# A change to a kernel

A Trainium2 kernel in raw Bass. Each change is traced through the code before it is run; then its result is given, and at the end why.

## The inputs

From the reference program:

~~~python
kernel_name = 'mk_decoder_postln_d1_seqx_r4_29a81e'
~~~

The reference program's inputs, by name, type and shape:

~~~text
x: float32 [2, 512, 1024]
pos_BxS: int32 [2, 512]
ctx_1024: float32 [2, 1024, 256]
L0_attn_Wq: float32 [1024, 1024]
L0_attn_bq: float32 [1024]
L0_attn_Wk: float32 [1024, 1024]
L0_attn_bk: float32 [1024]
L0_attn_Wv: float32 [1024, 1024]
L0_attn_bv: float32 [1024]
L0_attn_Wo: float32 [1024, 1024]
L0_attn_bo: float32 [1024]
L0_xattn_attn_read_w: float32 [256, 3, 4]
L0_xattn_attn_read_g: float32 [768]
L0_xattn_attn_read_b: float32 [768]
L0_xattn_qkv_w: float32 [3, 256, 256]
L0_xattn_attn_wod_w: float32 [264, 256]
L0_xattn_attn_wab_w: float32 [112, 256]
L0_xattn_attn_wab_b: float32 [112]
L0_xattn_attn_du_w: float32 [256, 8]
L0_xattn_attn_du_b: float32 [256]
L0_xattn_mlp_read_w: float32 [256, 2, 4]
L0_xattn_mlp_read_g: float32 [512]
L0_xattn_mlp_read_b: float32 [512]
L0_xattn_mlp_wod_w: float32 [264, 1024]
L0_xattn_mlp_wab_w: float32 [112, 1024]
L0_xattn_mlp_wab_b: float32 [112]
L0_xattn_mlp_du_w: float32 [256, 8]
L0_xattn_mlp_du_b: float32 [256]
L0_ffn_w_gate: int32 [2752, 1024]
L0_ffn_s_gate: float32 [2752]
L0_ffn_w_up: int32 [2752, 1024]
L0_ffn_s_up: float32 [2752]
L0_ffn_w_down: int32 [1024, 2752]
L0_ffn_s_down: float32 [1024]
~~~

## The kernel

This version passes the check below. Parts that the changes do not touch are left out, as marked.

~~~python
from contextlib import ExitStack
import numpy as np
import concourse.bass as bass
from concourse import mybir
F32 = mybir.dt.float32
F32R = mybir.dt.float32r
BF16 = mybir.dt.bfloat16
I32 = mybir.dt.int32
ALU = mybir.AluOpType
ACT = mybir.ActivationFunctionType
AX_X = mybir.AxisListType.X
P = 128
TOK = 1024
SEQ = 512
D = 1024
KC = D // P
NT = TOK // P
# ... lines 18 to 24 left out
HID = 256
# ... lines 26 to 29 left out
DR = 8
# ... lines 31 to 38 left out
class Chain:
    def __init__(self, eng, sem, per_turn):
        self.eng, self.sem, self.per_turn, self.start, self.n = eng, sem, per_turn, 0, 0
    def turn(self, i):
        self.start, self.n = i * self.per_turn, 0
    def __call__(self, ins):
        self.n += 1
        ins.then_inc(self.sem, 1)
        self.eng.wait_ge(self.sem, self.start + self.n)
    def full(self):
        assert self.n == self.per_turn, f"{self.n} instructions in a turn, {self.per_turn} said"
# ... lines 50 to 76 left out
    A.T = ps(f"{tag}_T", [P, 2, QB, P], F32)
# ... lines 78 to 106 left out
    def turn(h):
        _, qb, _ = step_of(h)
        pe.wait_ge(A.probs_ready, g * HALVES + h + 1)
        for j2 in range(2):
            m = 2 * h + j2
            if m >= 2:
                s = lifted_by_scalar(m - 2)
                pe.wait_ge(A.lifted_s if s else A.lifted_v,
                           g * (LIFTS_S if s else LIFTS_V) + lifts_until(m - 2, s))
            for kc in range(qb + 1):
                last = pe.transpose(A.T[:, m % 2, kc, :],
                                    A.probs[:, h % P_RING, j2, kc * P:(kc + 1) * P], ident[:, :])
            last.then_inc(A.turned, 1)
# ... lines 120 to 130 left out
        for kc in range(qb + 1):
# ... lines 132 to 173 left out
def attention_vector(dve, A, g, scale, chain, out_hi, out_lo):
    for s in range(HALVES + PV_LAG + 1):
# ... lines 176 to 194 left out
        if A.split_out and s > PV_LAG and (s - PV_LAG - 1) % 2:
            u = (s - PV_LAG - 1) // 2
            dve.wait_ge(A.out_hi, g * UNITS + u + 1)
            at = slice(u * P, (u + 1) * P)
            dve.tensor_tensor(out_lo[:, at], A.O[u % 2][:, 0:P], out_hi[:, at].bitcast(F32),
                              ALU.subtract).then_inc(A.out_lo, 1)
# ... lines 201 to 206 left out
        last = pool.tensor_tensor(p, p, A.inverse[:, h % P_RING, j2:j2 + 1].broadcast_to((P, n)), ALU.mult)
    last.then_inc(A.probs_ready, 1)
def constants(nc, sb, sem):
    C = Constants()
    C.ident = sb("ident", [P, P], F32)
    C.ident_bf = sb("ident_bf", [P, P], BF16)
    C.mask = sb("mask", [P, P], BF16)
    C.half = sb("minus_half", [P, 4], F32)
    C.eps = sb("eps", [P, 4], F32)
    made = sem("constants_made")
    with nc.Block() as block:
        @block.gpsimd
        def _(pool):
            pool.memset(C.ident[:, :], 0.0).then_inc(made, 1)
            pool.memset(C.ident_bf[:, :], 0.0).then_inc(made, 1)
            pool.memset(C.mask[:, :], 0.0).then_inc(made, 1)
            pool.memset(C.half[:, :], -0.5).then_inc(made, 1)
# ... lines 224 to 232 left out
def self_attention(nc, mem, sem, C, X, scratch):
    scale = (D // 32) ** -0.5
    with ExitStack() as ctx:
        sb, ps = mem(ctx)
# ... lines 237 to 243 left out
        Q = Heads(qh=sb("qh", [P, TOK], F32R), ql=sb("ql", [P, TOK], F32R),
# ... lines 245 to 251 left out
        x_loaded = [sem(f"x_loaded{r}") for r in range(2)]
# ... lines 253 to 258 left out
        dve_order, waits_met = sem("sa_dve_order"), sem("sa_pool_waits_met")
        with nc.Block() as block:
            @block.sync
            def _(sp):
                for m in range(3):
                    sp.dma_start(wraw[:, m, 0:D + 1], X["wqkv"][0, m]).then_inc(w_loaded[m], 16)
                for c in range(KC):
                    if c >= 2:
                        sp.wait_ge(x_lo, c - 1)
                    sp.dma_start(xraw[:, c % 2, :], X["xT"][:, c, :]).then_inc(x_loaded[c % 2], 16)
                def group(g, last):
                    if not last:
                        for m in range(3):
                            sp.wait_ge(w_split, 3 * g + m + 1)
                            sp.dma_start(wraw[:, m, 0:D + 1], X["wqkv"][g + 1, m]).then_inc(w_loaded[m], 16)
                    sp.wait_ge(A.out_hi, UNITS * (g + 1))
                    sp.dma_start(scratch["o_hi"][g], oh[:, :].bitcast(F32)).then_inc(stored_hi, 16)
                    sp.wait_ge(A.out_lo, UNITS * (g + 1))
                    sp.dma_start(scratch["o_lo"][g], ol[:, :].bitcast(F32)).then_inc(stored_lo, 16)
# ... lines 278 to 283 left out
            def _(pool):
                def split(m, g):
                    pool.wait_ge(w_loaded[m], 16 * (g + 1))
                    stand(pool, waits_met)
# ... lines 288 to 291 left out
                    pool.tensor_tensor(wl[:, m], raw, wh[:, m].bitcast(F32), ALU.subtract).then_inc(w_split, 1)
# ... lines 293 to 303 left out
            def _(pe):
                pe.wait_ge(x_lo, KC)
                with pe.Fori(0, SELF_GROUPS) as g:
                    for m in range(3):
                        pe.wait_ge(w_split, 3 * g + m + 1)
                        for half in range(2):
                            r = 2 * m + half
                            at = slice(half * SEQ, (half + 1) * SEQ)
# ... lines 312 to 314 left out
                            terms = [(w, x, c) for c in range(KC) for w, x in ((wh, xh), (wl, xh), (wh, xl))]
# ... lines 316 to 331 left out
            def _(act):
                for c in range(KC):
                    act.wait_ge(x_loaded[c % 2], 16 * (c // 2 + 1))
                    act.copy(xh[:, c, :], xraw[:, c % 2, :]).then_inc(x_hi, 1)
                with act.Fori(0, SELF_GROUPS) as g:
                    for r in range(6):
                        m, half = r // 2, r % 2
                        at = slice(half * SEQ, (half + 1) * SEQ)
                        dst = (Q.qh, Q.kh, vt)[m]
# ... lines 341 to 346 left out
            def _(dve):
                for c in range(KC):
                    dve.wait_ge(x_hi, c + 1)
                    dve.tensor_tensor(xl[:, c, :], xraw[:, c % 2, :], xh[:, c, :].bitcast(F32),
                                      ALU.subtract).then_inc(x_lo, 1)
                chain = Chain(dve, dve_order, HALVES)
                with dve.Fori(0, SELF_GROUPS) as g:
                    chain.turn(g)
                    for r in range(4):
                        m, half = r // 2, r % 2
                        at = slice(half * SEQ, (half + 1) * SEQ)
                        hi, lo = ((Q.qh, Q.ql), (Q.kh, Q.kl))[m]
                        dve.wait_ge(proj_hi, 6 * g + r + 1)
                        dve.scalar_tensor_tensor(lo[:, at], banks[r % 2][:, :], bias[:, m:m + 1],
                                                 hi[:, at].bitcast(F32), ALU.add,
                                                 ALU.subtract).then_inc(proj_lo, 1)
                    for r in range(2):
                        dve.wait_ge(v_turned, 2 * g + r + 1)
                        dve.tensor_copy(Q.v[:, 4 * r:4 * r + 4, :], A.T[:, r]).then_inc(v_ready, 1)
                    attention_vector(dve, A, g, scale, chain, oh, ol)
                    chain.full()
                    dve.wait_ge(stored_lo, 16 * (g + 1))
def rope_tables(nc, sb, sem, ctx_sb, X):
    nf = 8
    inv = (np.float32(1.0) / np.float32(10000.0) ** (np.arange(nf, dtype=np.float32) / np.float32(nf))).astype(np.float32)
    turn_parts = (6.28125, 0.0019350051879882812, 3.0199157e-07)
    magic = 12582912.0
    cos, sin = sb("cos", [P, NT, nf], F32), sb("sin", [P, NT, nf], F32)
    pos_i, pos = ctx_sb("pos_i", [P, NT], I32), ctx_sb("pos", [P, NT], F32)
    ang, k = ctx_sb("ang", [P, NT, nf], F32), ctx_sb("k", [P, NT, nf], F32)
    loaded, order, reduced, done = sem("pos_loaded"), sem("rope_order"), sem("rope_reduced"), sem("rope_done")
    with nc.Block() as block:
        @block.sync
        def _(sp):
            sp.dma_start(pos_i[:, :], X["pos"]).then_inc(loaded, 16)
        @block.vector
        def _(dve):
            chain = Chain(dve, order, 0)
            dve.wait_ge(loaded, 16)
            chain(dve.tensor_copy(pos[:, :], pos_i[:, :]))
            for f in range(nf):
                chain(dve.tensor_scalar(ang[:, :, f], pos[:, :], float(inv[f]), None, ALU.mult))
            for table, quarter in ((cos, 0.25), (sin, 0.0)):
                chain(dve.tensor_scalar(k[:, :, :], ang[:, :, :], float(1 / (2 * np.pi)), quarter, ALU.mult, ALU.add))
                chain(dve.tensor_scalar(k[:, :, :], k[:, :, :], magic, None, ALU.add))
                chain(dve.tensor_scalar(k[:, :, :], k[:, :, :], magic, None, ALU.subtract))
                src = ang
                for part in turn_parts:
                    chain(dve.scalar_tensor_tensor(table[:, :, :], k[:, :, :], -part, src[:, :, :], ALU.mult, ALU.add))
                    src = table
                chain(dve.tensor_scalar(table[:, :, :], table[:, :, :], float(2 * np.pi) * quarter, None, ALU.add))
                chain(dve.tensor_scalar(table[:, :, :], table[:, :, :], 3.1415925, -3.1415925, ALU.min, ALU.max))
            dve.sem_inc(reduced, 1)
        @block.scalar
        def _(act):
            act.wait_ge(reduced, 1)
            for t in (cos, sin):
                act.activation(t[:, :, :], t[:, :, :], ACT.Sin).then_inc(done, 1)
            act.wait_ge(done, 2)
    return cos, sin
# ... lines 407 to 417 stand in the diff
        bo = sb("bo", [P, D], F32)
        def two(name, shape, dt):
            return [sb(f"{name}{j}", shape, dt) for j in range(2)]
        oh_t, ol_t = two("oh_t", [P, KC, P], F32R), two("ol_t", [P, KC, P], F32R)
        x_t, x1 = two("x_t", [P, D], F32), two("x1", [P, D], F32)
        xt_t = two("xt_t", [P, KC, P], F32)
        yn, ynt = two("yn", [P, 3 * HID], F32), two("ynt", [P, 6, P], F32)
        qk_pad, v_pad = two("qk_pad", [P, 32, 32], F32), two("v_pad", [P, 16, 32], F32)
        qk_hi, qk_lo = two("qk_hi", [P, 8, P], F32R), two("qk_lo", [P, 8, P], F32R)
        rot = sb("rot", [P, 32, 2, 8], F32)
        rot_cross = sb("rot_cross", [P, 32, 2, 8], F32)
        stats, mv = two("stats", [P, 2, 6], F32), two("mv", [P, 2], F32)
        stats3, mv3 = two("stats3", [P, 3, 6], F32), two("mv3", [P, 2, 3], F32)
        rstd, rstd3 = two("rstd", [P, 1], F32), two("rstd3", [P, 3], F32)
# ... lines 432 to 664 stand in the diff
        slots = [Heads(qh=sb(f"xqh{s}", [P, TOK], F32R), ql=sb(f"xql{s}", [P, TOK], F32R),
                                 kh=sb(f"xkh{s}", [P, TOK], F32R), kl=sb(f"xkl{s}", [P, TOK], F32R),
                                 v=sb(f"xv{s}", [P, NT, P], F32)) for s in range(2)]
        out = sb("y_t", [P, TOK], F32)
        A = attention_buffers(sb, ps, sem, "xa", False)
        loaded = [sem(f"xqkv_loaded{s}") for s in range(2)]
        stored, dve_order = sem("y_stored"), sem("xa_dve_order")
        with nc.Block() as block:
            @block.sync
            def _(sp):
                def load(i, s):
                    g, q = 2 * i + s, slots[s]
                    for dst, src, c in ((q.qh, scratch["qk_hi"], g), (q.ql, scratch["qk_lo"], g),
                                        (q.kh, scratch["qk_hi"], g + 4), (q.kl, scratch["qk_lo"], g + 4)):
                        sp.dma_start(dst[:, :].bitcast(F32), src[c]).then_inc(loaded[s], 16)
                    sp.dma_start(q.v[:, :, :], scratch["v"].rearrange("t p n -> p t n")[:, :, bass.ds(g * P, P)]
                                 ).then_inc(loaded[s], 16)
                def turn(i, last):
                    for s in range(2):
                        g = 2 * i + s
                        sp.wait_ge(A.out_hi, UNITS * (g + 1))
                        sp.dma_start(scratch["y"][g], out[:, :]).then_inc(stored, 16)
                        if not last:
                            load(i + 1, s)
                for s in range(2):
                    load(0, s)
                with sp.Fori(0, X_GROUPS // 2 - 1) as i:
                    turn(i, False)
                turn(X_GROUPS // 2 - 1, True)
                sp.wait_ge(stored, 16 * X_GROUPS)
            @block.tensor
            def _(pe):
                with pe.Fori(0, X_GROUPS // 2) as i:
                    for s in range(2):
                        g = 2 * i + s
                        pe.wait_ge(loaded[s], 80 * (i + 1))
                        attention_tensor(pe, A, slots[s], C.ident, C.mask, C.ident_bf, g)
# ... lines 702 to 723 left out
def cross_write(nc, mem, sem, C, X, scratch):
# ... lines 725 to 728 left out
    with ExitStack() as ctx:
        sb, ps = mem(ctx)
# ... lines 731 to 734 left out
        read_w = sb("read_w2", [P, KC, 64], F32)
        gamma, beta = sb("gamma2", [P, 2 * HID], F32), sb("beta2", [P, 2 * HID], F32)
# ... lines 737 to 739 left out
        y_t, x1, low = some(G, "y_tile", [P, 4, P]), some(G, "x1_tile", [P, D]), some(G, "low", [DR + 1, P])
# ... lines 741 to 749 left out
        yn, ynt = some(G, "yn2", [P, 2 * HID]), some(G, "ynt2", [P, 4, P])
        silu = some(2, "silu", [P, HID])
        stats, mv = some(G, "stats_w", [P, 2, 6]), some(G, "mv_w", [P, 2])
        stats2, mv2 = some(G, "stats_r", [P, 2, 6]), some(G, "mv_r", [P, 2, 2])
        rstd, rstd2 = some(G, "rstd_w", [P, 1]), some(G, "rstd_r", [P, 2])
        T = ps("T4", [P, KC, P], F32)
# ... lines 756 to 767 left out
        E = {n: sem(f"w_{n}") for n in names}
        x2_stored = sem("x2_stored")
        dve_order, pool_order, act_order = sem("w_dve_order"), sem("w_pool_order"), sem("w_act_order")
        waits_met = sem("w_dve_waits_met")
# ... lines 772 to 775 left out
        with nc.Block() as block:
            @block.sync
            def _(sp):
                def load_y(i, j):
                    sp.dma_start(y_t[j][:, :, :], scratch["y"].rearrange("g p t -> p g t")[
                        :, :, bass.ds((G * i + j) * P, P)]).then_inc(y_loaded[j], 16)
                def load_x1(i, j):
                    sp.dma_start(x1[j][:, :], scratch["x1"][G * i + j]).then_inc(x1_loaded[j], 16)
                def turn(i, last):
                    if not last:
                        for j in range(G):
                            sp.wait_ge(F[0]["w_done"], G * i + j + 1)
                            load_y(i + 1, j)
                    for j in range(G):
                        if not last:
                            sp.wait_ge(E["resid_ready"], G * i + j + 1)
                            load_x1(i + 1, j)
                        sp.wait_ge(E["x2_ready"], G * i + j + 1)
                        sp.dma_start(scratch["x2"][G * i + j], h[j][:, :]).then_inc(x2_stored, 16)
                load_y(0, 0)
                for dst, src in ((wod[0][:, :, :], X["wod"][0]), (wlow[0][:, :, :], X["wlow"][0]),
                                 (wab_b[0][:, :], X["wab_b"][0]), (du[0][:, :], X["du"][0])):
                    sp.dma_start(dst, src).then_inc(first_loaded, 16)
# ... lines 799 to 802 left out
                for dst, src in ((read_w[:, :, :], X["read2"]), (gamma[:, :], X["g2"]), (beta[:, :], X["b2"]),
# ... lines 804 to 806 left out
                    sp.dma_start(dst, src).then_inc(rest_loaded, 16)
# ... lines 808 to 810 left out
                sp.wait_ge(x2_stored, 16 * NT)
            @block.tensor
            def _(pe):
# ... lines 814 to 841 left out
                def read(i, j):
                    pe.wait_ge(E["h_lifted"], G * i + j + 1)
                    if j >= 2:
                        pe.wait_ge(E["yn_normed"], G * i + j - 1)
# ... lines 846 to 848 left out
                    last.then_inc(E["read_done"], 1)
                pe.wait_ge(first_loaded, 16 * 4)
                pe.wait_ge(ones_made, G)
                with pe.Fori(0, TURNS) as i:
# ... lines 853 to 864 left out
                    for j in range(G):
                        pe.wait_ge(E["yn_ready"], G * i + j + 1)
                        if j:
                            pe.wait_ge(E["yn_lifted"], G * i + j)
# ... lines 869 to 872 left out
                        for q in range(4):
# ... lines 874 to 876 left out
                            for gu in range(2):
                                for m in range(2):
                                    for kc in range(2):
                                        at = (2 * q + m) * P
# ... lines 881 to 1085 left out
        sb, ps = mem(ctx)
# ... lines 1087 to 1106 left out
        acc_zero, ones_made, waits_met = sem("acc_zero"), sem("ffn_ones_made"), sem("ffn_pe_waits_met")
# ... lines 1108 to 1186 left out
                def turn(i, last):
                    for s in range(2):
                        present = whether_lower(i, s)
                        pe.wait_ge(w_lo, 6 * i + 2 * s + 2)
                        if s == 0:
                            pe.wait_ge(total_read, 3 * i + 1)
                        chosen(present, lambda lower: gate_up_half(i, s, 0, lower))
                        if s == 0:
                            pe.wait_ge(added, NT * i + 1)
                        total_of(i, s + 1)
                        chosen(present, lambda lower: gate_up_half(i, s, 1, lower))
                    present = whether_lower(i, 2)
                    pe.wait_ge(total_read, 3 * (i + 1))
                    chosen(present, lambda lower: [down(i, t, lower) for t in range(4)])
                    if not last:
                        pe.wait_ge(h_ready, 4 * (i + 1))
                        total_of(i + 1, 0)
                    chosen(present, lambda lower: [down(i, t, lower) for t in range(4, NT)])
# ... lines 1205 to 1224 left out
                def turn(i, last):
                    for n in (2, 3):
                        upper(i, n)
                    for n in range(4):
                        s, th = n // 2, n % 2
                        if th == 0:
                            act.wait_ge(s_loaded[s], 16 * (i + 1))
                        act.wait_ge(gu_done, 4 * i + n + 1)
                        act.activation(gate[:, n % 2, :], G[th][:, :], ACT.Silu,
                                       scale=scales[:, s, 0:1]).then_inc(gate_ready, 1)
                        act.wait_ge(h_ready, 4 * i + n + 1)
                        act.copy(hh[:, s, th * SEQ:(th + 1) * SEQ], hf[:, n % 2, :]).then_inc(h_hi, 1)
                        if n == 0:
                            for k in (4, 5):
                                upper(i, k)
                        if n == 2 and not last:
                            for k in (0, 1):
                                upper(i + 1, k)
# ... lines 1243 to 1289 left out
                def turn(i, last):
                    for n in (2, 3):
                        split(i, n)
                    for n in range(4):
                        gated(i, n)
                        if n in (0, 2):
                            read_total(i, 1 + n // 2)
                        gated_lower(i, n)
                        if n == 0:
                            for k in (4, 5):
                                split(i, k)
                        if n == 2 and not last:
                            for k in (0, 1):
                                split(i + 1, k)
                    for t in range(NT):
                        add(i, t)
                        if not last and t == 4:
                            read_total(i + 1, 0)
# ... lines 1308 to 1323 left out
        sb, _ = mem(ctx)
# ... lines 1325 to 1328 left out
        stats, mv = [sb(f"stats_f{j}", [P, 2, 6], F32) for j in range(2)], [sb(f"mv_f{j}", [P, 2], F32) for j in range(2)]
        rstd = [sb(f"rstd_f{j}", [P, 1], F32) for j in range(2)]
        scale_loaded = sem("s_down_loaded")
        x2_loaded = [sem(f"x2_loaded{j}") for j in range(2)]
        scaled, resid, stats_ready, rstd_ready, o_ready, stored = (
            sem(f"f_{n}") for n in ("scaled", "resid", "stats_ready", "rstd_ready", "o_ready", "stored"))
        dve_order, pool_order, waits_met = sem("f_dve_order"), sem("f_pool_order"), sem("f_dve_waits_met")
# ... lines 1336 to 1341 left out
                def turn(i, last):
                    for j in range(2):
                        if not last:
                            sp.wait_ge(resid, 2 * i + j + 1)
                            sp.dma_start(x2[j][:, :], scratch["x2"][2 * i + 2 + j]).then_inc(x2_loaded[j], 16)
                    for j in range(2):
                        sp.wait_ge(o_ready, 2 * i + j + 1)
                        sp.dma_start(out[2 * i + j], o[j][:, :]).then_inc(stored, 16)
# ... lines 1350 to 1388 left out
    scratch = {
        n: nc.dram_tensor(f"scratch_{n}", shape, F32, kind="Internal").ap() for n, shape in (
            ("o_hi", (SELF_GROUPS, P, TOK)), ("o_lo", (SELF_GROUPS, P, TOK)), ("x1", (NT, P, D)),
            ("qk_hi", (8, P, TOK)), ("qk_lo", (8, P, TOK)), ("v", (NT, P, 512)),
            ("y", (X_GROUPS, P, TOK)), ("x2", (NT, P, D)))}
# ... lines 1394 to 1398 left out
        def sem(name):
            taken.append(nc.alloc_semaphore(name=name))
            return taken[-1]
# ... lines 1402 to 1406 left out
        sb, _ = mem(outer)
        C = constants(nc, sb, sem)
# ... lines 1409 to 1466 left out
def kernel(**inputs):
# ... lines 1468 to 1471 left out
    aps = {k: nc.dram_tensor(f"in_{k}", v.shape, mybir.dt.from_np(v.dtype), kind="ExternalInput").ap()
           for k, v in arrays.items()}
    X = dict(aps)
# ... lines 1475 to 1480 left out
~~~

## The check

Each version is built for the chip and then run in the instruction-level simulator with its race detector on. The run must end, and the outputs must be finite and agree with the reference within bounds. A version can fail by a data race, a semaphore race, a deadlock, NaN or inf, wrong values, a read of memory that it has not written, or a refusal by the build. The simulator fills memory that was never written with NaN and refuses most reads of bytes that still belong to an earlier tile.

## Change 1, to the kernel above

~~~diff
--- before.py
+++ after.py
@@ -407,11 +407,21 @@
 def rstd_of(pool, C, out, var, n, order, done):
     order(pool.tensor_tensor(out, var, C.eps[:, 0:n], ALU.add))
     pool.tensor_tensor(out, out, C.half[:, 0:n], ALU.pow).then_inc(done, 1)
+def pipeline(eng, step):
+    LAGS = 3
+    for s in range(LAGS):
+        step(s, s, lambda lag: lag <= s)
+    with eng.Fori(0, (NT - LAGS) // 2) as i:
+        for k in range(2):
+            step(2 * i + LAGS + k, LAGS + k, lambda lag: True)
+    for s in range(LAGS + (NT - LAGS) // 2 * 2, NT + LAGS):
+        step(s, s, lambda lag: 0 <= s - lag < NT)
 def cross_read(nc, mem, sem, C, X, scratch, cos, sin):
     with ExitStack() as ctx:
         sb, ps = mem(ctx)
+        RAW = 3
         woh, wol = sb("woh", [P, KC, D], F32R), sb("wol", [P, KC, D], F32R)
-        woraw = sb("woraw", [P, 2, D], F32)
+        woraw = sb("woraw", [P, RAW, D], F32)
         read_w = sb("read_w", [P, KC, 96], F32)
         qkv_w = sb("qkv_w", [P, 2, 3, HID], F32)
         gamma, beta = sb("gamma", [P, 3 * HID], F32), sb("beta", [P, 3 * HID], F32)
@@ -432,233 +442,249 @@
         Wo, T = ps("Wo", [P, D], F32), ps("T2", [P, KC, P], F32)
         R, QKV = ps("R", [P, 2, SEQ], F32), ps("QKV", [P, 2, SEQ], F32)
         R4 = R[:, :, 0:384].rearrange("p a (c o h) -> p a c o h", c=4, o=3)
-        wo_loaded = [sem(f"wo_loaded{r}") for r in range(2)]
+        wo_loaded = [sem(f"wo_loaded{r}") for r in range(RAW)]
         wo_hi, wo_lo, weights_loaded = sem("wo_hi"), sem("wo_lo"), sem("read_weights_loaded")
         padded = sem("pads_zeroed")
         o_loaded = [sem(f"o_loaded{j}") for j in range(2)]
         x_loaded = [sem(f"x_tile_loaded{j}") for j in range(2)]
         names = ("wo_done", "xb_ready", "stats_ready", "rstd_ready", "x1_ready", "x1_turned", "x1_lifted",
                  "read_done", "stats3_ready", "rstd3_ready", "yn_scaled", "yn_ready", "yn_turned", "yn_lifted",
-                 "qkv_done", "v_copied", "rotated", "qk_turned", "qk_hi_ready", "qk_lo_ready", "resid_done",
+                 "qkv_done", "v_copied", "rotated", "qk_turned", "qk_hi_ready", "resid_done",
                  "yn_normed")
         E = {n: sem(f"r_{n}") for n in names}
-        x1_stored, v_stored, qk_stored = sem("x1_stored"), sem("v_stored"), sem("qk_stored")
-        dve_order, pool_order, waits_met = sem("r_dve_order"), sem("r_pool_order"), sem("r_dve_waits_met")
+        qk_lo_ready, v_stored, qk_stored = sem("r_qk_lo_ready"), sem("v_stored"), sem("qk_stored")
+        x1_stored = sem("x1_stored")
+        crossed, gathered, gathered3 = sem("r_crossed"), sem("r_gathered"), sem("r_gathered3")
+        pool_order, pool_order3, waits_met = sem("r_pool_order"), sem("r_pool_order3"), sem("r_dve_waits_met")
         with nc.Block() as block:
             @block.sync
             def _(sp):
-                for n, (dst, src) in enumerate(((read_w[:, :, :], X["read1"]), (qkv_w[:, :, :, :], X["qkv_w"]),
-                                                (gamma[:, :], X["g1"]), (beta[:, :], X["b1"]), (bo[:, :], X["bo"]))):
-                    sp.dma_start(dst, src).then_inc(weights_loaded, 16)
-                for c in range(KC):
-                    if c >= 2:
-                        sp.wait_ge(wo_lo, c - 1)
-                    sp.dma_start(woraw[:, c % 2, :], X["wo"][:, c, :]).then_inc(wo_loaded[c % 2], 16)
-                def load(i, j):
-                    at = bass.ds((2 * i + j) * P, P)
+                sp.sem_inc(v_stored, 2 * 16)
+                sp.sem_inc(qk_stored, 2 * 32)
+                def load(t, j):
+                    at = bass.ds(t * P, P)
                     sp.dma_start(oh_t[j][:, :, :].bitcast(F32),
                                  scratch["o_hi"].rearrange("g p t -> p g t")[:, :, at]).then_inc(o_loaded[j], 16)
                     sp.dma_start(ol_t[j][:, :, :].bitcast(F32),
                                  scratch["o_lo"].rearrange("g p t -> p g t")[:, :, at]).then_inc(o_loaded[j], 16)
-                    sp.dma_start(x_t[j][:, :], X["x"][2 * i + j]).then_inc(x_loaded[j], 16)
-                def turn(i, last):
-                    for j in range(2):
-                        if not last:
-                            sp.wait_ge(E["wo_done"], 2 * i + j + 1)
-                            sp.wait_ge(E["x1_ready"], 2 * i + j + 1)
-                            load(i + 1, j)
-                    for j in range(2):
-                        sp.wait_ge(E["x1_ready"], 2 * i + j + 1)
-                        sp.dma_start(scratch["x1"][2 * i + j], x1[j][:, :]).then_inc(x1_stored, 16)
-                    for j in range(2):
-                        sp.wait_ge(E["v_copied"], 2 * i + j + 1)
-                        sp.dma_start(scratch["v"][2 * i + j], v_pad[j][:, :, :].rearrange("p a b -> p (a b)")
-                                     ).then_inc(v_stored, 16)
-                    for j in range(2):
-                        at = bass.ds((2 * i + j) * P, P)
-                        for ready, dst, src in ((E["qk_hi_ready"], scratch["qk_hi"], qk_hi), (E["qk_lo_ready"], scratch["qk_lo"], qk_lo)):
-                            sp.wait_ge(ready, 2 * i + j + 1)
+                    sp.dma_start(x_t[j][:, :], X["x"][t]).then_inc(x_loaded[j], 16)
+                def load_wo(c):
+                    sp.dma_start(woraw[:, c % RAW, :], X["wo"][:, c, :]).then_inc(wo_loaded[c % RAW], 16)
+                load_wo(0)
+                load(0, 0)
+                for c in range(1, KC):
+                    if c >= RAW:
+                        sp.wait_ge(wo_lo, c - RAW + 1)
+                    load_wo(c)
+                for dst, src in ((bo[:, :], X["bo"]), (read_w[:, :, :], X["read1"]), (gamma[:, :], X["g1"]),
+                                 (beta[:, :], X["b1"]), (qkv_w[:, :, :, :], X["qkv_w"])):
+                    sp.dma_start(dst, src).then_inc(weights_loaded, 16)
+                def step(s, r, active):
+                    if active(0) and active(-1):
+                        if r >= 1:
+                            sp.wait_ge(E["wo_done"], s)
+                            sp.wait_ge(E["x1_ready"], s)
+                        load(s + 1, (r + 1) % 2)
+                    if active(3):
+                        j = (r - 3) % 2
+                        at = bass.ds((s - 3) * P, P)
+                        for ready, dst, src in ((E["qk_hi_ready"], scratch["qk_hi"], qk_hi),
+                                                (qk_lo_ready, scratch["qk_lo"], qk_lo)):
+                            sp.wait_ge(ready, s - 3 + 1 + (2 if ready is qk_lo_ready else 0))
                             sp.dma_start(dst.rearrange("c p t -> p c t")[:, :, at],
                                          src[j][:, :, :].bitcast(F32)).then_inc(qk_stored, 16)
-                for j in range(2):
-                    load(0, j)
-                with sp.Fori(0, NT // 2 - 1) as i:
-                    turn(i, False)
-                turn(NT // 2 - 1, True)
+                    if active(0):
+                        sp.wait_ge(E["x1_ready"], s + 1)
+                        sp.dma_start(scratch["x1"][s], x1[r % 2][:, :]).then_inc(x1_stored, 16)
+                    if active(2):
+                        sp.wait_ge(E["v_copied"], s - 2 + 1)
+                        sp.dma_start(scratch["v"][s - 2], v_pad[r % 2][:, :, :].rearrange("p a b -> p (a b)")
+                                     ).then_inc(v_stored, 16)
+                pipeline(sp, step)
                 sp.wait_ge(x1_stored, 16 * NT)
-                sp.wait_ge(v_stored, 16 * NT)
-                sp.wait_ge(qk_stored, 32 * NT)
+                sp.wait_ge(v_stored, 16 * NT + 2 * 16)
+                sp.wait_ge(qk_stored, 32 * NT + 2 * 32)
             @block.tensor
             def _(pe):
-                pe.wait_ge(wo_lo, KC)
-                pe.wait_ge(weights_loaded, 80)
-                with pe.Fori(0, NT // 2) as i:
-                    for j in range(2):
-                        pe.wait_ge(o_loaded[j], 32 * (i + 1))
-                        if j:
-                            pe.wait_ge(E["resid_done"], 2 * i + j)
-                        for half in range(2):
-                            at = slice(half * SEQ, (half + 1) * SEQ)
-                            terms = [(o, w, c) for c in range(KC)
-                                     for o, w in ((oh_t[j], woh), (ol_t[j], woh), (oh_t[j], wol))]
-                            for n, (o, w, c) in enumerate(terms):
-                                last = pe.matmul(Wo[:, at], o[:, c, :], w[:, c, at], start=(n == 0),
-                                                 stop=(n == len(terms) - 1))
-                        last.then_inc(E["wo_done"], 1)
-                    for j in range(2):
-                        pe.wait_ge(E["x1_ready"], 2 * i + j + 1)
-                        if j:
-                            pe.wait_ge(E["x1_lifted"], 2 * i + j)
+                def project(s, j, half, part, first):
+                    at = slice(half * SEQ, (half + 1) * SEQ)
+                    for c in range(part * KC // 2, (part + 1) * KC // 2):
+                        if first and half == 0:
+                            pe.wait_ge(wo_lo, c + 1)
+                        for n, (o, w) in enumerate(((oh_t[j], woh), (ol_t[j], woh), (oh_t[j], wol))):
+                            last = pe.matmul(Wo[:, at], o[:, c, :], w[:, c, at], start=(c == 0 and n == 0),
+                                             stop=(c == KC - 1 and n == 2), skip_group_check=True)
+                    return last
+                def step(s, r, active):
+                    if active(0):
+                        pe.wait_ge(o_loaded[r % 2], 16 * (s - r % 2) + 32)
+                        if r >= 1:
+                            pe.wait_ge(E["resid_done"], s)
+                        for part in range(2):
+                            project(s, r % 2, 0, part, r == 0)
+                    if active(3):
+                        pe.wait_ge(E["rotated"], s - 3 + 1)
+                        for c in range(8):
+                            last = pe.transpose(T[:, c, :], qk_pad[(r - 3) % 2][:, 4 * c:4 * c + 4, :].rearrange(
+                                "p a b -> p (a b)"), C.ident[:, :])
+                        last.then_inc(E["qk_turned"], 1)
+                    if active(0):
+                        project(s, r % 2, 1, 0, False)
+                    if active(1):
+                        pe.wait_ge(E["x1_ready"], s - 1 + 1)
+                        pe.wait_ge(qk_lo_ready, s)
                         for c in range(KC):
-                            last = pe.transpose(T[:, c, :], x1[j][:, c * P:(c + 1) * P], C.ident[:, :])
+                            last = pe.transpose(T[:, c, :], x1[(r - 1) % 2][:, c * P:(c + 1) * P], C.ident[:, :])
                         last.then_inc(E["x1_turned"], 1)
-                    for j in range(2):
-                        pe.wait_ge(E["x1_lifted"], 2 * i + j + 1)
-                        if j:
-                            pe.wait_ge(E["yn_normed"], 2 * i + j)
+                    if active(0):
+                        project(s, r % 2, 1, 1, False).then_inc(E["wo_done"], 1)
+                    if active(1):
+                        if r == 1:
+                            pe.wait_ge(weights_loaded, 80)
+                        pe.wait_ge(E["x1_lifted"], s - 1 + 1)
+                        if r >= 2:
+                            pe.wait_ge(E["yn_normed"], s - 1)
                         for c in range(KC):
-                            last = pe.matmul(R[:, c // 4, (c % 4) * 96:(c % 4 + 1) * 96], xt_t[j][:, c, :],
+                            last = pe.matmul(R[:, c // 4, (c % 4) * 96:(c % 4 + 1) * 96], xt_t[(r - 1) % 2][:, c, :],
                                              read_w[:, c, :], start=True, stop=True)
                         last.then_inc(E["read_done"], 1)
-                    for j in range(2):
-                        pe.wait_ge(E["yn_ready"], 2 * i + j + 1)
-                        if j:
-                            pe.wait_ge(E["yn_lifted"], 2 * i + j)
+                    elif active(3):
+                        pe.wait_ge(qk_lo_ready, s)
+                    if active(2):
+                        pe.wait_ge(E["yn_ready"], s - 2 + 1)
                         for c in range(6):
-                            last = pe.transpose(T[:, c, :], yn[j][:, c * P:(c + 1) * P], C.ident[:, :])
+                            last = pe.transpose(T[:, c, :], yn[r % 2][:, c * P:(c + 1) * P], C.ident[:, :])
                         last.then_inc(E["yn_turned"], 1)
-                    for j in range(2):
-                        pe.wait_ge(E["yn_lifted"], 2 * i + j + 1)
-                        if j:
-                            pe.wait_ge(E["rotated"], 2 * i + j)
-                            pe.wait_ge(E["v_copied"], 2 * i + j)
+                        pe.wait_ge(E["yn_lifted"], s - 2 + 1)
+                        if r >= 3:
+                            pe.wait_ge(E["rotated"], s - 2)
+                            pe.wait_ge(E["v_copied"], s - 2)
                         for o in range(3):
                             for kc in range(2):
                                 last = pe.matmul(QKV[:, o // 2, (o % 2) * HID:(o % 2 + 1) * HID],
-                                                 ynt[j][:, 2 * o + kc, :], qkv_w[:, kc, o, :],
+                                                 ynt[r % 2][:, 2 * o + kc, :], qkv_w[:, kc, o, :],
                                                  start=(kc == 0), stop=(kc == 1))
                         last.then_inc(E["qkv_done"], 1)
-                    for j in range(2):
-                        pe.wait_ge(E["rotated"], 2 * i + j + 1)
-                        if j:
-                            pe.wait_ge(E["qk_hi_ready"], 2 * i + j)
-                            pe.wait_ge(E["qk_lo_ready"], 2 * i + j)
-                        for c in range(8):
-                            last = pe.transpose(T[:, c, :], qk_pad[j][:, 4 * c:4 * c + 4, :].rearrange(
-                                "p a b -> p (a b)"), C.ident[:, :])
-                        last.then_inc(E["qk_turned"], 1)
-                    pe.wait_ge(E["qk_hi_ready"], 2 * i + 2)
-                    pe.wait_ge(E["qk_lo_ready"], 2 * i + 2)
+                pipeline(pe, step)
             @block.scalar
             def _(act):
                 for c in range(KC):
-                    act.wait_ge(wo_loaded[c % 2], 16 * (c // 2 + 1))
-                    act.copy(woh[:, c, :], woraw[:, c % 2, :]).then_inc(wo_hi, 1)
+                    act.wait_ge(wo_loaded[c % RAW], 16 * (c // RAW + 1))
+                    act.copy(woh[:, c, :], woraw[:, c % RAW, :]).then_inc(wo_hi, 1)
                 act.wait_ge(padded, 4)
-                with act.Fori(0, NT // 2) as i:
-                    for j in range(2):
-                        act.wait_ge(E["x1_turned"], 2 * i + j + 1)
-                        act.copy(xt_t[j][:, :, :], T[:, :, :]).then_inc(E["x1_lifted"], 1)
-                    for j in range(2):
-                        act.wait_ge(E["yn_turned"], 2 * i + j + 1)
-                        act.copy(ynt[j][:, :, :], T[:, 0:6, :]).then_inc(E["yn_lifted"], 1)
-                    for j in range(2):
-                        act.wait_ge(E["qkv_done"], 2 * i + j + 1)
-                        act.copy(v_pad[j][:, :, 0:16], QKV[:, 1, 0:HID].rearrange("p (h d) -> p h d", h=16)
-                                 ).then_inc(E["v_copied"], 1)
-                    for j in range(2):
-                        act.wait_ge(E["qk_turned"], 2 * i + j + 1)
+                def step(s, r, active):
+                    if active(3):
+                        j = (r - 3) % 2
+                        act.wait_ge(E["qk_turned"], s - 3 + 1)
+                        act.wait_ge(qk_stored, 32 * (s - 3 + 1))
                         act.mul(qk_hi[j][:, 0:4, :], T[:, 0:4, :], 0.25)
                         act.copy(qk_hi[j][:, 4:8, :], T[:, 4:8, :]).then_inc(E["qk_hi_ready"], 1)
-                    act.wait_ge(v_stored, 32 * (i + 1))
-                    act.wait_ge(qk_stored, 64 * (i + 1))
+                    if active(1):
+                        act.wait_ge(E["x1_turned"], s - 1 + 1)
+                        act.copy(xt_t[(r - 1) % 2][:, :, :], T[:, :, :]).then_inc(E["x1_lifted"], 1)
+                    if active(2):
+                        act.wait_ge(E["yn_turned"], s - 2 + 1)
+                        act.copy(ynt[r % 2][:, :, :], T[:, 0:6, :]).then_inc(E["yn_lifted"], 1)
+                        act.wait_ge(E["qkv_done"], s - 2 + 1)
+                        act.wait_ge(v_stored, 16 * (s - 2 + 1))
+                        act.copy(v_pad[r % 2][:, :, 0:16], QKV[:, 1, 0:HID].rearrange("p (h d) -> p h d", h=16)
+                                 ).then_inc(E["v_copied"], 1)
+                pipeline(act, step)
             @block.vector
             def _(dve):
+                dve.sem_inc(qk_lo_ready, 2)
                 for c in range(KC):
                     dve.wait_ge(wo_hi, c + 1)
-                    dve.tensor_tensor(wol[:, c, :], woraw[:, c % 2, :], woh[:, c, :].bitcast(F32),
+                    dve.tensor_tensor(wol[:, c, :], woraw[:, c % RAW, :], woh[:, c, :].bitcast(F32),
                                       ALU.subtract).then_inc(wo_lo, 1)
-                chain = Chain(dve, dve_order, 10)
-                with dve.Fori(0, NT // 2) as i:
-                    chain.turn(i)
-                    for j in range(2):
-                        dve.wait_ge(E["xb_ready"], 2 * i + j + 1)
-                        dve.wait_ge(E["wo_done"], 2 * i + j + 1)
+                def step(s, r, active):
+                    if active(3):
+                        t, j = s - 3, (r - 3) % 2
+                        dve.wait_ge(E["qkv_done"], t + 1)
+                        qk = QKV[:, 0, :].rearrange("p (h s f) -> p h s f", h=32, s=2)
+                        cs, sn = cos[:, bass.ds(t, 1), :], sin[:, bass.ds(t, 1), :]
+                        dve.tensor_tensor(rot[:, :, :, :].rearrange("p h s f -> p (h s) f"),
+                                          QKV[:, 0, :].rearrange("p (h f) -> p h f", f=8),
+                                          cs.broadcast_to((P, 64, 8)), ALU.mult)
+                        dve.tensor_tensor(rot_cross[:, :, 0, :], qk[:, :, 1, :],
+                                          sn.broadcast_to((P, 32, 8)), ALU.mult)
+                        dve.tensor_tensor(rot_cross[:, :, 1, :], qk[:, :, 0, :],
+                                          sn.broadcast_to((P, 32, 8)), ALU.mult).then_inc(crossed, 1)
+                        dve.wait_ge(crossed, t + 1)
+                        dve.tensor_tensor(qk_pad[j][:, :, 0:8], rot[:, :, 0, :], rot_cross[:, :, 0, :],
+                                          ALU.subtract)
+                        dve.tensor_tensor(qk_pad[j][:, :, 8:16], rot[:, :, 1, :], rot_cross[:, :, 1, :],
+                                          ALU.add).then_inc(E["rotated"], 1)
+                        dve.wait_ge(E["qk_hi_ready"], t + 1)
+                        dve.scalar_tensor_tensor(qk_lo[j][:, 0:4, :], T[:, 0:4, :], 0.25,
+                                                 qk_hi[j][:, 0:4, :].bitcast(F32), ALU.mult, ALU.subtract)
+                        dve.tensor_tensor(qk_lo[j][:, 4:8, :], T[:, 4:8, :], qk_hi[j][:, 4:8, :].bitcast(F32),
+                                          ALU.subtract).then_inc(qk_lo_ready, 1)
+                    if active(0):
+                        j = r % 2
+                        dve.wait_ge(E["xb_ready"], s + 1)
+                        dve.wait_ge(E["wo_done"], s + 1)
                         dve.tensor_tensor(x_t[j][:, :], Wo[:, :], x_t[j][:, :], ALU.add).then_inc(E["resid_done"], 1)
-                        dve.wait_ge(E["resid_done"], 2 * i + j + 1)
+                        dve.wait_ge(E["resid_done"], s + 1)
                         dve.bn_stats(stats[j][:, 0, :], x_t[j][:, 0:SEQ])
-                        chain(dve.bn_stats(stats[j][:, 1, :], x_t[j][:, SEQ:D]))
+                        dve.bn_stats(stats[j][:, 1, :], x_t[j][:, SEQ:D]).then_inc(gathered, 1)
+                        dve.wait_ge(gathered, s + 1)
                         stand(dve, waits_met)
                         dve.bn_aggr(mv[j][:, :], stats[j][:, :, :]).then_inc(E["stats_ready"], 1)
-                    for j in range(2):
-                        dve.wait_ge(E["rstd_ready"], 2 * i + j + 1)
-                        dve.tensor_scalar(x1[j][:, :], x_t[j][:, :], mv[j][:, 0:1], rstd[j][:, 0:1],
-                                          ALU.subtract, ALU.mult).then_inc(E["x1_ready"], 1)
-                    for j in range(2):
-                        dve.wait_ge(E["read_done"], 2 * i + j + 1)
+                    if active(1):
+                        t, j = s - 1, (r - 1) % 2
+                        dve.wait_ge(E["read_done"], t + 1)
                         for o in range(3):
                             ins = dve.bn_stats(stats3[j][:, o, :], R4[:, :, :, o, :])
-                        chain(ins)
+                        ins.then_inc(gathered3, 1)
+                        dve.wait_ge(gathered3, t + 1)
                         stand(dve, waits_met)
                         for o in range(3):
                             ins = dve.bn_aggr(mv3[j][:, :, o], stats3[j][:, o, :])
                         ins.then_inc(E["stats3_ready"], 1)
-                        dve.wait_ge(E["rstd3_ready"], 2 * i + j + 1)
+                    if active(0):
+                        j = r % 2
+                        dve.wait_ge(E["rstd_ready"], s + 1)
+                        if r >= 2:
+                            dve.wait_ge(E["x1_turned"], s - 1)
+                            dve.wait_ge(x1_stored, 16 * (s - 1))
+                        dve.tensor_scalar(x1[j][:, :], x_t[j][:, :], mv[j][:, 0:1], rstd[j][:, 0:1],
+                                          ALU.subtract, ALU.mult).then_inc(E["x1_ready"], 1)
+                    if active(1):
+                        t, j = s - 1, (r - 1) % 2
+                        dve.wait_ge(E["rstd3_ready"], t + 1)
                         for o in range(3):
                             ins = dve.tensor_scalar(
                                 yn[j][:, o * HID:(o + 1) * HID].rearrange("p (a c h) -> p a c h", a=2, c=4),
                                 R4[:, :, :, o, :], mv3[j][:, 0, o:o + 1], rstd3[j][:, o:o + 1],
                                 ALU.subtract, ALU.mult)
                         ins.then_inc(E["yn_normed"], 1)
-                    for j in range(2):
-                        dve.wait_ge(E["qkv_done"], 2 * i + j + 1)
-                        qk = QKV[:, 0, :].rearrange("p (h s f) -> p h s f", h=32, s=2)
-                        cs = cos[:, bass.ds(2 * i + j, 1), :]
-                        sn = sin[:, bass.ds(2 * i + j, 1), :]
-                        chain(dve.tensor_tensor(rot[:, :, :, :].rearrange("p h s f -> p (h s) f"),
-                                                QKV[:, 0, :].rearrange("p (h f) -> p h f", f=8),
-                                                cs.broadcast_to((P, 64, 8)), ALU.mult))
-                        chain(dve.tensor_tensor(rot_cross[:, :, 0, :], qk[:, :, 1, :],
-                                                sn.broadcast_to((P, 32, 8)), ALU.mult))
-                        chain(dve.tensor_tensor(rot_cross[:, :, 1, :], qk[:, :, 0, :],
-                                                sn.broadcast_to((P, 32, 8)), ALU.mult))
-                        dve.tensor_tensor(qk_pad[j][:, :, 0:8], rot[:, :, 0, :], rot_cross[:, :, 0, :],
-                                          ALU.subtract)
-                        dve.tensor_tensor(qk_pad[j][:, :, 8:16], rot[:, :, 1, :], rot_cross[:, :, 1, :],
-                                          ALU.add).then_inc(E["rotated"], 1)
-                        dve.wait_ge(E["rotated"], 2 * i + j + 1)
-                    for j in range(2):
-                        dve.wait_ge(E["qk_hi_ready"], 2 * i + j + 1)
-                        dve.scalar_tensor_tensor(qk_lo[j][:, 0:4, :], T[:, 0:4, :], 0.25,
-                                                 qk_hi[j][:, 0:4, :].bitcast(F32), ALU.mult, ALU.subtract)
-                        dve.tensor_tensor(qk_lo[j][:, 4:8, :], T[:, 4:8, :], qk_hi[j][:, 4:8, :].bitcast(F32),
-                                          ALU.subtract).then_inc(E["qk_lo_ready"], 1)
-                    chain.full()
-                    dve.wait_ge(x1_stored, 32 * (i + 1))
-                    dve.wait_ge(qk_stored, 64 * (i + 1))
+                pipeline(dve, step)
             @block.gpsimd
             def _(pool):
                 for t in (*qk_pad, *v_pad):
                     pool.memset(t[:, :, :], 0.0).then_inc(padded, 1)
                 pool.wait_ge(weights_loaded, 80)
-                order = Chain(pool, pool_order, 4)
-                with pool.Fori(0, NT // 2) as i:
-                    order.turn(i)
-                    for j in range(2):
-                        pool.wait_ge(x_loaded[j], 16 * (i + 1))
+                order = Chain(pool, pool_order, 1)
+                order3 = Chain(pool, pool_order3, 1)
+                def step(s, r, active):
+                    if active(0):
+                        j = r % 2
+                        order.turn(s)
+                        pool.wait_ge(x_loaded[j], 8 * (s - j) + 16)
                         pool.tensor_tensor(x_t[j][:, :], x_t[j][:, :], bo[:, :], ALU.add).then_inc(E["xb_ready"], 1)
-                    for j in range(2):
-                        pool.wait_ge(E["stats_ready"], 2 * i + j + 1)
+                        pool.wait_ge(E["stats_ready"], s + 1)
                         rstd_of(pool, C, rstd[j][:, :], mv[j][:, 1:2], 1, order, E["rstd_ready"])
-                    for j in range(2):
-                        pool.wait_ge(E["stats3_ready"], 2 * i + j + 1)
-                        rstd_of(pool, C, rstd3[j][:, :], mv3[j][:, 1, :], 3, order, E["rstd3_ready"])
-                    for j in range(2):
-                        pool.wait_ge(E["yn_normed"], 2 * i + j + 1)
+                    if active(1):
+                        t, j = s - 1, (r - 1) % 2
+                        order3.turn(t)
+                        pool.wait_ge(E["stats3_ready"], t + 1)
+                        rstd_of(pool, C, rstd3[j][:, :], mv3[j][:, 1, :], 3, order3, E["rstd3_ready"])
+                        pool.wait_ge(E["yn_normed"], t + 1)
                         pool.tensor_tensor(yn[j][:, :], yn[j][:, :], gamma[:, :], ALU.mult).then_inc(E["yn_scaled"], 1)
-                        pool.wait_ge(E["yn_scaled"], 2 * i + j + 1)
+                        pool.wait_ge(E["yn_scaled"], t + 1)
                         pool.tensor_tensor(yn[j][:, :], yn[j][:, :], beta[:, :], ALU.add).then_inc(E["yn_ready"], 1)
-                    order.full()
+                pipeline(pool, step)
 def cross_attention(nc, mem, sem, C, scratch):
     with ExitStack() as ctx:
         sb, ps = mem(ctx)
~~~

### Trace

1. Diff hunks in order.
- `pipeline` is new: each engine runs steps s = 0..10 over tiles, with lags 0..3.
- `woraw` and `wo_loaded` go from 2 to 3 slots.
- Semaphores: `dve_order` goes. `crossed`, `gathered`, `gathered3`, `pool_order3` come. `qk_lo_ready` leaves `E`.
- SP: credits of 32 on `v_stored` and 64 on `qk_stored`, a new load order, and stores spread over the steps.
- PE: Wo split by half and part; T, R and QKV interleaved across tiles.
- ACT and DVE: end-of-turn store waits replaced by waits inside the steps on `qk_stored`, `v_stored`, `x1_stored`.
- Pool: two chains of one per turn.

2. `pipeline`. NT = 8 gives s = 0,1,2, then `Fori(0, 2)` with s = 3,4 and 5,6 (r = 3,4 each time), then s = 7..10. The parity of r equals that of s, because s − r = 2i. `active(-1)` at s = 7 asks whether 8 < 8, so nothing loads tile 8. Every tile meets every lag once. Closed.

3. Space. `woraw` grows by 4 KiB per partition. The printed tiles of this block: woh and wol 64, woraw 12, read_w 3, qkv_w 6, gamma and beta 6, bo 4, oh_t and ol_t 16, x_t and x1 16, xt_t 8, yn and ynt 12, pads 12, qk_hi and qk_lo 16, rot pair 4. That is about 179 KiB plus small tiles, well under the usable 208 KiB.

4. Wo loading. Slot c % 3 is reloaded after `sp.wait_ge(wo_lo, c - RAW + 1)`: c = 3 waits 1, so DVE is done with chunk 0, whose ACT read came before it. ACT waits `16 * (c // RAW + 1)`, with one DMA in flight per slot semaphore. PE waits `wo_lo >= c + 1` for each chunk during half 0 of tile 0. Closed.

5. Input tiles. `o_loaded[r % 2]` waits 32, 32, 64, 64 for s = 0..3: two DMAs per tile, both counted. `x_loaded` waits 16, 16, 32, 32. The refill `load(s + 1, ...)` follows `wo_done >= s` and `x1_ready >= s`, the last readers of that slot. Closed.

6. PSUM T. Does any transpose overwrite an unread T? The qk transposes follow the previous step's `yn_lifted` wait. The x1 transposes wait `qk_lo_ready >= s`: the credit of 2 plus tiles 0..s−3 gives exactly s, and at s = 3 it needs tile 0. The yn transposes follow `x1_lifted`, or at s = 9 `qk_lo_ready >= 9`, that is 2 + 7 tiles. Closed.

7. PSUM Wo, R, QKV. Wo is rewritten after `resid_done >= s`. Its halves lie in separate banks, so the `start` of one half does not clear the other half's bits (the Trainium skill's PSUM page limits the cleared region to the bank). R waits `yn_normed >= s - 1`. QKV waits `rotated` and `v_copied >= s - 2`. Closed.

8. Deadlock at a middle step, s = 4. DVE starts with tile 1's rotation, `qkv_done` having come from PE step 3. It then awaits `qk_hi_ready` 2. PE reaches those transposes after half 0 of tile 4, which needs `resid_done` 4 from DVE step 3. ACT handles them first in its step. PE then needs `x1_ready` 4 (DVE step 3) and `qk_lo_ready` 4, finishes Wo, and DVE continues. Pool serves `stats_ready` before `stats3_ready`, matching DVE. At s = 9 and 10 only drained lags remain. No cycle found.

9. DVE scratch. `crossed` is raised by the third product and DVE waits for it before the combining ops; VectorE's queue is strict FIFO by the skill, so the earlier products precede the third. `gathered` is likewise on the last `bn_stats`. Pool's `order` and `order3` each make one call per turn, with targets s + 1 and t + 1. `stand` is left out, so its effect on `waits_met` cannot be checked. Zeroed pads reach DVE through ACT's `padded` wait, then `yn_lifted`, then `qkv_done`. Closed as far as printed.

10. `x1_stored`. DVE at s ≥ 2: `dve.wait_ge(x1_stored, 16 * (s - 1))` before rewriting `x1[j]`. SP: `sp.wait_ge(E["x1_ready"], s + 1)`, then a store with `.then_inc(x1_stored, 16)`. At s = 2 DVE needs store 0 to have read `x1[0]`, and waits for 16. Is store 1 possibly already issued? `x1_ready` reaches 2 in DVE step 1, and SP step 1 waits for nothing from `x1_stored`. So stores 0 and 1 can both be in flight on one semaphore when DVE waits for 16.

11. Does queue order separate them? Both are SP DMAs. The Trainium skill's DMA page says completion is not FIFO per issuing engine: each of up to 16 SDMA engines adds its own part, and with two DMAs in flight on one semaphore a wait for the first can be met by increments of the second. It calls for one semaphore per in-flight slot. With store 1's early engines done and one engine of store 0 late, 16 is reached while `x1[0]` is still being read. No other line orders DVE's write behind store 0: `x1_turned >= s - 1` covers PE's read only, and SP waits on `x1_stored` only at the end.

12. `v_stored`. ACT for tile t waits `16 * (t + 1)`. Tiles 0 and 1 pass on the credit. Tile 2 waits 48 = 32 + 16, store 0, before writing `v_pad[0]`. Store 1 was released by `v_copied` 2 and may be in flight too. Same ambiguity.

13. `qk_stored`. Tile 2 waits 96 = 64 + 32, the two stores of tile 0. The two of tile 1 may be in flight as well, so four DMAs share one count. Same ambiguity. The old code waited `32 * (i + 1)` and `64 * (i + 1)`, everything issued up to the end of the turn, so no partial count existed. The final SP waits in the new code are also full counts and are sound.

14. Weighing. Slots, PSUM reuse, lags and progress all close. Three waits ask for an earlier DMA's share of a semaphore while a later DMA can add to it, first `x1_stored >= 16` at s = 2. That is a wait that different increments can meet, and the unordered reuse of `x1[0]` follows from it. Whether the detector treats same-queue DMAs as ordered is not printed, which leaves some chance of a pass. The forecast is a semaphore race, with a data race on the stored tile as the lesser possibility.

Verdict before the run: it fails with a semaphore race (chance of passing: 27 in 100).

### Result

The version failed with a semaphore race.

~~~text
SemaphoreRace: Activation (I-2566) waits for semaphore $138 qk_stored >= 192, which can be met by SP (I-1834) (incremented it to 176), SP (I-1836) (incremented it to 192) and also by SP (I-1848) (incremented it to 208), SP (I-1850) (incremented it to 224): on hardware the wait may pass after either.
~~~

## Trying a fix

Steps 10 to 13 found this fault. Tile 5's wait for `qk_stored` 192 means credit 64 plus 128 from tiles 0 to 3; tile 4's stores, reaching 208 and 224, can replace tile 3's. A semaphore per buffer slot separates them, likewise for `x1_stored` and `v_stored`.

~~~diff
--- before.py
+++ after.py
@@ -453,6 +453,8 @@
                  "yn_normed")
         E = {n: sem(f"r_{n}") for n in names}
-        qk_lo_ready, v_stored, qk_stored = sem("r_qk_lo_ready"), sem("v_stored"), sem("qk_stored")
-        x1_stored = sem("x1_stored")
+        qk_lo_ready = sem("r_qk_lo_ready")
+        v_stored = [sem(f"v_stored{j}") for j in range(2)]
+        qk_stored = [sem(f"qk_stored{j}") for j in range(2)]
+        x1_stored = [sem(f"x1_stored{j}") for j in range(2)]
         crossed, gathered, gathered3 = sem("r_crossed"), sem("r_gathered"), sem("r_gathered3")
         pool_order, pool_order3, waits_met = sem("r_pool_order"), sem("r_pool_order3"), sem("r_dve_waits_met")
@@ -460,6 +462,7 @@
             @block.sync
             def _(sp):
-                sp.sem_inc(v_stored, 2 * 16)
-                sp.sem_inc(qk_stored, 2 * 32)
+                for j in range(2):
+                    sp.sem_inc(v_stored[j], 16)
+                    sp.sem_inc(qk_stored[j], 32)
                 def load(t, j):
                     at = bass.ds(t * P, P)
@@ -493,16 +496,17 @@
                             sp.wait_ge(ready, s - 3 + 1 + (2 if ready is qk_lo_ready else 0))
                             sp.dma_start(dst.rearrange("c p t -> p c t")[:, :, at],
-                                         src[j][:, :, :].bitcast(F32)).then_inc(qk_stored, 16)
+                                         src[j][:, :, :].bitcast(F32)).then_inc(qk_stored[j], 16)
                     if active(0):
                         sp.wait_ge(E["x1_ready"], s + 1)
-                        sp.dma_start(scratch["x1"][s], x1[r % 2][:, :]).then_inc(x1_stored, 16)
+                        sp.dma_start(scratch["x1"][s], x1[r % 2][:, :]).then_inc(x1_stored[r % 2], 16)
                     if active(2):
                         sp.wait_ge(E["v_copied"], s - 2 + 1)
                         sp.dma_start(scratch["v"][s - 2], v_pad[r % 2][:, :, :].rearrange("p a b -> p (a b)")
-                                     ).then_inc(v_stored, 16)
+                                     ).then_inc(v_stored[r % 2], 16)
                 pipeline(sp, step)
-                sp.wait_ge(x1_stored, 16 * NT)
-                sp.wait_ge(v_stored, 16 * NT + 2 * 16)
-                sp.wait_ge(qk_stored, 32 * NT + 2 * 32)
+                for j in range(2):
+                    sp.wait_ge(x1_stored[j], 8 * NT)
+                    sp.wait_ge(v_stored[j], 8 * NT + 16)
+                    sp.wait_ge(qk_stored[j], 16 * NT + 32)
             @block.tensor
             def _(pe):
@@ -577,5 +581,5 @@
                         j = (r - 3) % 2
                         act.wait_ge(E["qk_turned"], s - 3 + 1)
-                        act.wait_ge(qk_stored, 32 * (s - 3 + 1))
+                        act.wait_ge(qk_stored[j], 16 * (s - 3 - j) + 32)
                         act.mul(qk_hi[j][:, 0:4, :], T[:, 0:4, :], 0.25)
                         act.copy(qk_hi[j][:, 4:8, :], T[:, 4:8, :]).then_inc(E["qk_hi_ready"], 1)
@@ -587,5 +591,5 @@
                         act.copy(ynt[r % 2][:, :, :], T[:, 0:6, :]).then_inc(E["yn_lifted"], 1)
                         act.wait_ge(E["qkv_done"], s - 2 + 1)
-                        act.wait_ge(v_stored, 16 * (s - 2 + 1))
+                        act.wait_ge(v_stored[r % 2], 8 * (s - 2 - r % 2) + 16)
                         act.copy(v_pad[r % 2][:, :, 0:16], QKV[:, 1, 0:HID].rearrange("p (h d) -> p h d", h=16)
                                  ).then_inc(E["v_copied"], 1)
@@ -648,5 +652,5 @@
                         if r >= 2:
                             dve.wait_ge(E["x1_turned"], s - 1)
-                            dve.wait_ge(x1_stored, 16 * (s - 1))
+                            dve.wait_ge(x1_stored[j], 8 * (s - j))
                         dve.tensor_scalar(x1[j][:, :], x_t[j][:, :], mv[j][:, 0:1], rstd[j][:, 0:1],
                                           ALU.subtract, ALU.mult).then_inc(E["x1_ready"], 1)
~~~

Each slot's next store is issued only after the tile was rewritten, hence after the wait, so no uncounted increment can meet it. At tile 5 the `qk_stored[1]` wait is 96: credit 32 plus tiles 1 and 3. Final counts are 64, 80 and 160. Three more semaphores are taken, and no buffer space. The risk is a second fault behind the first one, in the interleaved DVE scratch or PSUM reuse; the counts themselves close. Chance of passing: 86 in 100.

The patched version passed the check.

The run confirms that the patched version builds, ends and agrees with the reference; it was not run on a chip. The patch cures the fault: each wait counts only its own slot's stores, and the pipeline and the credits stay. It gives up no overlap and costs three semaphores. The `x1_stored` and `v_stored` hunks were mended by the same rule, but no run tested them alone, so their need is not proven.

## Why change 1 failed

The deciding rule is in the message and on the Trainium skill's DMA page: completion is not FIFO per issuing engine, and DMAs in flight on one semaphore can fill each other's count. An increment that a wait did not count is safe when it is ordered after that wait or after the counted increments. The next tile's stores were ordered after neither: they use the other slot, and SP waits on `qk_stored` only at the end.

Before the change, the end-of-turn waits asked for every store issued so far, so no uncounted store was in flight.

On a chip. ACT could overwrite `qk_hi[1]` while its store still reads (not run).

The trace in hindsight. Step 11 brought in the shared-semaphore rule, and step 13, which carried it to `qk_stored`, decided. Step 14 put `x1_stored >= 16` at s = 2 first; the message names a later wait, on `qk_stored`. Step 11 is too strong in saying that no other line orders DVE's write behind store 0. SP issues `load(2, 0)` after store 0, PE waits for it on `o_loaded[0]`, and DVE waits for `wo_done` 3 before it rewrites `x1[0]`. Within one ring a later packet's write comes after an earlier packet's read, so where the load uses every ring that the store used, the store has read `x1[0]` by then. Steps 12 and 13 pass over the same kind of path for tile 2. Tile 5's wait on `qk_stored` has no such path: tile 3's stores are issued after `load(7, 1)`, the last load. The counts in steps 12 and 13 recount correctly: 48 = 32 + 16 and 96 = 64 + 32. The result settles step 14's doubt for the reported wait: issue from one SP queue does not order the increments of two DMAs, which may be spread over several engines. The `x1_stored` and `v_stored` waits have the same form but were not reported; the patched version splits all three by slot. Step 9 rested on the left-out `stand`; the patched version leaves those calls unchanged and passes.

To carry over. When an end-of-turn wait for all stores becomes a per-tile wait in a pipeline, check whether a later tile's DMA can add to the same semaphore while ordered neither after the wait nor after the increments that it counts; if so, a semaphore per buffer slot is one cure.
